# A change to a kernel

A Trainium2 kernel in raw Bass. Each change is traced through the code before it is run; then its result is given, and at the end why.

## The inputs

The reference program's inputs, by name, type and shape:

~~~text
x: float32 [1250, 1024]
src: int32 [20000]
dst: int32 [20000]
edge_weight: float32 [20000]
L0_gnn_wenc: float32 [500, 1024]
L0_gnn_benc: float32 [500]
L0_gnn_wdec: float32 [1024, 500]
L0_gnn_bdec: float32 [1024]
L0_gnn_conv_weight: float32 [500, 500]
L0_gnn_lin_weight: float32 [500, 500]
L0_ffn_rhs: float32 [1024, 1024]
L1_gnn_W1: float32 [1024, 512]
L1_gnn_b1: float32 [512]
L1_gnn_Wg: float32 [4, 1024, 1]
L1_gnn_bg: float32 [4, 1]
L1_ffn_W_r: float32 [1024, 1024]
L1_ffn_W_k: float32 [1024, 1024]
L1_ffn_W_v: float32 [1024, 1024]
L1_ffn_mu_r: float32 [1024]
L1_ffn_mu_k: float32 [1024]
~~~

## The kernel

This version passes the check below. Parts that the changes do not touch are left out, as marked.

~~~python
from contextlib import ExitStack
import concourse.bass as bass
from concourse import mybir
F32 = mybir.dt.float32
BF16 = mybir.dt.bfloat16
F32R = mybir.dt.float32r
I32 = mybir.dt.int32
I16 = mybir.dt.int16
ALU = mybir.AluOpType
ACT = mybir.ActivationFunctionType
AX = mybir.AxisListType
N, D, E = 1250, 1024, 20000
TN = 125
NT = N // TN
CH = E // TN
EMB = 500
MB = EMB // TN
KD = D // 128
H = 512
STEPS = 4
W = 25
NWIN = N // W
PADN = N + W
HALF = 512
MAGIC = float(3 << 22)
EPS = 1e-5
COLS = [(0, 418), (418, 416), (834, 416)]
PACK = 2048
RING = 5
PARTS = 3 * NT
SLOTS = 4
# ... lines 32 to 45 stand in the diff
        def sb(name, shape, dt=F32):
            return ctx.enter_context(nc.sbuf_tensor(name, shape, dt))
        arena_low = sb("arena_low", [128, SPLIT])
        arena_high = sb("arena_high", [128, ARENA - SPLIT])
        arena_base = nc.sbuf_base - 4 * ARENA
        def own(name, off, shape, dt=F32R):
            return nc.alloc_sbuf_tensor_at(name, shape, dt, offset=arena_base + 4 * off)
        def aligned(off):
            return -(-off // 8) * 8
        def at(off, n, rows=TN):
            if off + n <= SPLIT:
                return arena_low[0:rows, off:off + n]
            return arena_high[0:rows, off - SPLIT:off - SPLIT + n]
        def tiles(off, a, b, rows=TN):
            return at(off, a * b, rows).rearrange("p (a b) -> p a b", b=b)
        edges = tiles(0, 2 * NT, PADN)
        counts = edges[:, NT:2 * NT, :]
        X = tiles(0, NT, D)
        o_tail = NT * D
        raw2 = [at(o_tail + b * D, D, 128) for b in range(2)]
        xT = tiles(o_tail, KD, TN, 128)
        o_a = aligned(2 * NT * PADN)
# ... lines 68 to 75 left out
        state = own("state", o_b, [128, NT, H], F32)[0:TN]
        o_c = aligned(o_b + NT * H)
# ... lines 78 to 81 left out
        m_scratch = own("m_scratch", o_c, [128, RING, 4 * TN], F32)
        o_hi = aligned(o_c + RING * 4 * TN)
        o_lo = aligned(o_hi + RING * 4 * TN)
        m_hi = own("m_hi", o_hi, [128, RING, 4 * TN])
        m_lo = own("m_lo", o_lo, [128, RING, 4 * TN])
        diag = tiles(o_lo + RING * 4 * TN, NT, TN)
# ... lines 88 to 94 stand in the diff
        linw = tiles(o_e + 2 * D, MB, EMB)
        raw1 = [at(o_e + b * D, D, 128) for b in range(2)]
# ... lines 97 to 103 stand in the diff
        wg_row = [at(o_f + b * D, D) for b in range(2)]
        deg_sum_rows = at(o_f + 2 * D, N)
        first_counts = at(o_f + 2 * D, N // 2).bitcast(I16)
        def columns(i, k=1):
            return at(o_f + i * CH, k * CH)
        e_int = columns(0, 2).bitcast(I32).rearrange("p (a c) -> p a c", a=2)
        e_f = columns(2, 2).rearrange("p (a c) -> p a c", a=2)
        e_w = columns(4)
        w_part = columns(5, 3).rearrange("p (a c) -> p a c", a=3)
        src_lo, s0, s1, s2, key0, key = (columns(8 + i) for i in range(6))
        base_i = columns(14).bitcast(I32)
        extremes = at(o_d, 2 * CH).rearrange("p (a c) -> p a c", a=2)
        reduced = at(o_d + 2 * CH, 2 * CH).rearrange("p (a c) -> p a c", a=2)
# ... lines 117 to 139 stand in the diff
        iota = sb("iota", [128, NT * W], BF16)
        win_start = sb("win_start", [128, NWIN])
        st = sb("st", [128, 12])
# ... lines 143 to 159 left out
        mu = sb("mu", [128, 4, KD])
        ps = ctx.enter_context(nc.psum_tensor("ps", [128, 8, HALF], F32))
        def bank(i, n=HALF, rows=TN, o=0):
            return ps[0:rows, i, o:o + n]
        def tile_of(a, t):
            return a[:, bass.ds(t, 1), :].rearrange("p a d -> p (a d)")
        ld_edges, ld_enc, ld_conv, ld_lin, ld_dec = (sem("ld_edges"), sem("ld_enc"), sem("ld_conv"),
                                                       sem("ld_lin"), sem("ld_dec"))
        ld_x = [sem("ld_x0"), sem("ld_x1")]
        ld_X = [sem(f"ld_X{i}") for i in range(len(X_PARTS))]
        ld_raw1 = [sem("ld_raw1_0"), sem("ld_raw1_1")]
# ... lines 171 to 177 stand in the diff
        ln_var, ln_std, ln_step, ln_out = sem("ln_var"), sem("ln_std"), sem("ln_step"), sem("ln_out")
        turned, turned_out = sem("turned"), sem("turned_out")
        prep, prep_max, npass_set, window_set = sem("prep"), sem("prep_max"), sem("npass_set"), sem("window_set")
        hot_ready, chunk_sum, chunk_added, edges_done = (sem("hot_ready"), sem("chunk_sum"), sem("chunk_added"),
                                                         sem("edges_done"))
        deg_sum, deg_col, deg_root, dis_set = sem("deg_sum"), sem("deg_col"), sem("deg_root"), sem("dis_set")
        counts_set = sem("counts_set")
        mm, mm_out = sem("mm"), sem("mm_out")
        dec_mm, dec_out, xb_ready = sem("dec_mm"), sem("dec_out"), sem("xb_ready")
        rabs, rmax, rmax_all, rscale, rmul, rround, rq = (sem("rabs"), sem("rmax"), sem("rmax_all"), sem("rscale"), sem("rmul"),
                                                    sem("rround"), sem("rq"))
        q_step, q_turned, q_copied = sem("q_step"), sem("q_turned"), sem("q_copied")
        int_mm, int_scaled, x2_ready = sem("int_mm"), sem("int_scaled"), sem("x2_ready")
        g0_mm, g0_out, g0_added, dots = sem("g0_mm"), sem("g0_out"), sem("g0_added"), sem("dots")
        bias_set, diag_set, a_row, tanh_out = sem("bias_set"), sem("diag_set"), sem("a_row"), sem("tanh_out")
# ... lines 193 to 203 stand in the diff
        rhs_t = rhs.rearrange("(k p) n -> p k n", p=128)
        NG = 12 + NT + 12
        NM = STEPS * PARTS
        part_list = [(g, t0, cnt, s) for g, (t0, cnt) in enumerate(GROUPS) for s in range(NT)]
        block = ctx.enter_context(nc.Block())
        @block.sync
        def _(sp):
# ... lines 211 to 213 left out
            for t in range(NT):
                if t >= 2:
                    sp.wait_ge(ln_out, t - 1)
                sp.dma_start(xin[t % 2], x_t[:, t, :]).then_inc(ld_x[t % 2], 16)
# ... lines 218 to 225 stand in the diff
            sp.dma_start(linw, lin_t.rearrange("(k p) m -> p k m", p=TN)).then_inc(ld_lin, 16)
            sp.dma_start(bdec_row, bdec.partition_broadcast(TN)).then_inc(ld_bdec, 16)
            sp.wait_ge(mm, 12)
            sp.dma_start(wdec, wdec_t.rearrange("(k p) m -> p k m", p=TN)).then_inc(ld_dec, 16)
            sp.wait_ge(mm, 12 + NT)
            with sp.Fori(0, KD - 1, 2) as k:
                for b in range(2):
                    sp.wait_ge(rmax, k)
                    sp.dma_start(raw1[b], tile_of(rhs_t, k + b)).then_inc(ld_raw1[b], 16)
            sp.wait_ge(mm, NG)
            for i, (t0, k) in enumerate(X_PARTS):
                sp.dma_start(X[:, t0:t0 + k, :], x_t[:, t0:t0 + k, :]).then_inc(ld_X[i], 16)
            with sp.Fori(0, KD - 1, 2) as k:
                for b in range(2):
                    sp.wait_ge(rq, k)
                    sp.dma_start(raw2[b], tile_of(rhs_t, k + b)).then_inc(ld_raw2[b], 16)
# ... lines 242 to 244 left out
            sp.dma_start(b1_row, b1.partition_broadcast(TN)).then_inc(ld_b1, 16)
            sp.wait_ge(xb_ready, NT)
            sp.dma_start(wg_row[0], Wg[0].partition_broadcast(TN)).then_inc(ld_wg[0], 16)
# ... lines 248 to 268 stand in the diff
            pool.memset(ones[:], 1.0).then_inc(consts, 1)
            pool.memset(ident[:], 0.0).then_inc(consts, 1)
            pool.memset(identb[:], 0.0).then_inc(consts, 1)
            pool.wait_ge(consts, 4)
            for m in (ident, identb):
                pool.affine_select(out=m[:], in_=m[:], compare_op=ALU.not_equal, fill=1.0, base=0,
# ... lines 275 to 302 left out
            for t in range(NT):
# ... lines 304 to 306 left out
                pool.tensor_tensor(X[:, t, :], X[:, t, :], bdec_row, ALU.add).then_inc(xb_ready, 1)
                if t < KD:
                    pool.wait_ge(ld_raw2[t % 2], 16 * (t // 2 + 1))
                    pool.tensor_tensor(raw2[t % 2], raw2[t % 2], inv_row, ALU.mult).then_inc(rmul, 1)
            with pool.Fori(0, NT) as t:
# ... lines 312 to 331 stand in the diff
                dve.bn_stats(st[0:TN, 0:6], xt[:, 0:HALF]).then_inc(ln_step, 1)
                dve.bn_stats(st[0:TN, 6:12], xt[:, HALF:D]).then_inc(ln_step, 1)
                dve.wait_ge(ln_step, n * 3 + 2)
                dve.bn_aggr(mv[0:TN, :], st[0:TN, :]).then_inc(ln_var, 1)
                dve.wait_ge(ln_std, n + 1)
                dve.reciprocal(rstd[0:TN, :], std[0:TN, :]).then_inc(ln_step, 1)
                dve.wait_ge(ln_step, n * 3 + 3)
            def normalise(dst_ap, xt):
                dve.tensor_scalar(dst_ap, xt, mv[0:TN, 0:1], rstd[0:TN, :],
                                  ALU.subtract, ALU.mult).then_inc(ln_out, 1)
            dve.wait_ge(consts, 8)
            count = [0]
# ... lines 344 to 487 left out
            def integer_tile(t):
                if t > 2:
                    dve.wait_ge(dots, 2 * t - 4)
                for h in range(2):
# ... lines 492 to 498 left out
                    xh = X[:, t, h * HALF:(h + 1) * HALF]
# ... lines 500 to 528 left out
            def matrix_part(k, p):
                g, t0, cnt, s = part_list[p]
# ... lines 531 to 537 left out
            def new_state(k, g):
                t0, cnt = GROUPS[g]
                if k == 0 and g == 0:
                    dve.wait_ge(g0_added, NT)
                for t in range(t0, t0 + cnt):
                    if t < t0 + cnt - 1:
                        dve.wait_ge(g_mm, k * (NT - len(GROUPS)) + t - g + 1)
                    else:
                        dve.wait_ge(slot_free, k * PARTS + (g + 1) * NT)
                    dve.scalar_tensor_tensor(state[:, t, :], bank(t % 5), dis_c[0:TN, t:t + 1], state[:, t, :],
                                             ALU.mult, ALU.add).then_inc(g_out, 1)
            def next_inputs(k, g):
                t0, cnt = GROUPS[g]
# ... lines 551 to 560 left out
            for k in range(STEPS):
                for p in range(PARTS):
# ... lines 563 to 565 left out
                    if p == RING - 1 and k:
                        new_state(k - 1, 2)
                        next_inputs(k - 1, 2)
                    if p == NT + RING - 1:
                        new_state(k, 0)
                        next_inputs(k, 0)
# ... lines 572 to 616 stand in the diff
                act.wait_ge(ln_var, n + 1)
                act.activation(std[0:TN, :], mv[0:TN, 1:2], ACT.Sqrt, bias=eps[0:TN, :]).then_inc(ln_std, 1)
            act.wait_ge(consts, 8)
            for t in range(NT):
                root(t)
                for half in range(2):
                    act.wait_ge(turned, 2 * t + half + 1)
                    act.activation(xlnT[:, 4 * half:4 * half + 4, t * TN:(t + 1) * TN],
                                   bank(2 * (t % 2) + half, 4 * TN, 128).rearrange("p (k n) -> p k n", k=4),
                                   ACT.Copy).then_inc(turned_out, 1)
            def weigh(c, b, i):
                act.wait_ge(plain_ready, i + 1)
                for p in range(2):
                    last = act.activation(lo_hot[:, b, p, 0:TN], lo_hot[:, b, 3, 0:TN], ACT.Copy,
                                          scale=w_part[:, p, bass.ds(c, 1)])
                last.then_inc(part01_ready, 1)
            def group_out(n):
                act.wait_ge(mm, n + 1)
                if n < 12:
                    c0, cn = COLS[n // MB]
# ... lines 637 to 680 left out
            def x_copy(t):
                for half in range(2):
                    act.wait_ge(g0_mm, t)
                    act.wait_ge(turned, 2 * NT + 2 * t + half + 1)
                    act.activation(xT[:, 4 * half:4 * half + 4, :],
                                   bank(2 + half, 4 * TN, 128).rearrange("p (k n) -> p k n", k=4),
                                   ACT.Copy).then_inc(turned_out, 1)
            act.wait_ge(rq, KD)
            root(2 * NT)
            with act.Fori(0, NT - 1) as t:
# ... lines 691 to 696 stand in the diff
                    act.wait_ge(slot_free, k * PARTS + p - RING + 1)
                act.wait_ge(m_set, k * PARTS + p + 1)
                act.activation(m_hi[0:TN, p % RING, m], m_scratch[0:TN, p % RING, m], ACT.Copy).then_inc(hi_set, 1)
            def step(k, first):
                for p, (g, t0, cnt, s) in enumerate(part_list):
                    if g == 0:
                        if not first:
                            act.wait_ge(g_out, k * NT + s - NT + 1)
                            act.wait_ge(slot_free, k * PARTS + s - NT + 1)
                        act.activation(g_hi[0:TN, s, :], state[:, s, :], ACT.Copy,
                                       scale=dis_c[0:TN, s:s + 1]).then_inc(g_hi_set, 1)
# ... lines 708 to 712 left out
                    if p >= RING or not first:
                        act.wait_ge(lo_set, k * PARTS + p - RING + 1)
                    act.activation(m_scratch[0:TN, p % RING, 0:cnt * TN], bank(5 + g, cnt * TN), ACT.Tanh,
                                   bias=bias_b[0:TN, k * NT + s:k * NT + s + 1]).then_inc(tanh_out, 1)
                    if p:
                        high_part(k, p - 1, first)
                high_part(k, PARTS - 1, first)
# ... lines 720 to 772 stand in the diff
                for half in range(2):
                    for k in range(4):
                        f = 4 * half + k
                        t = pe.transpose(bank(banks[half], TN, 128, k * TN), tile[:, f * 128:(f + 1) * 128],
                                         ident[0:TN, 0:TN])
                    t.then_inc(done, 1)
            pe.wait_ge(consts, 8)
            for t in range(NT):
                b = t % 2
                pe.wait_ge(ln_out, t + 1)
# ... lines 783 to 794 left out
            def dense_product(i):
                if i < 12 * KD:
                    n, k = divmod(i, KD)
                    c0, cn = COLS[n // MB]
# ... lines 799 to 804 left out
                    last = pe.matmul(bank(n % 4, cn), wenc[:, k, m * TN:(m + 1) * TN],
# ... lines 806 to 808 left out
                else:
# ... lines 810 to 816 left out
                    last = pe.matmul(bank(n % 4, EMB), hT[:, k, t * TN:(t + 1) * TN], convw[:, k, :],
# ... lines 818 to 834 left out
            def degrees():
                pe.wait_ge(deg_rows, NT - 1)
                for t in range(NT):
                    last = pe.matmul(bank(4, 1, TN, t), deg_sum_rows[:, t * TN:(t + 1) * TN], ones[0:TN, 0:1],
# ... lines 839 to 843 left out
            for m in range(MB):
                for i, (c0, cn) in enumerate(COLS):
# ... lines 846 to 851 left out
                    for k in range(MB):
                        last = pe.matmul(bank(n % 4, cn), linw[:, k, m * TN:(m + 1) * TN], hT[:, k, c0:c0 + cn],
# ... lines 854 to 868 left out
            for t in range(NT):
                for h in range(2):
                    if t >= 2:
                        pe.wait_ge(dec_out, 2 * (t - 2) + h + 1)
                    for k in range(MB):
                        last = pe.matmul(bank(2 * (t % 2) + h), houtT[:, k, t * TN:(t + 1) * TN],
# ... lines 875 to 879 left out
            def integer_product(t):
                pe.wait_ge(q_copied, t + 1)
                pe.wait_ge(int_scaled, 2 * t)
                for h in range(2):
                    for k in range(KD):
                        lhs = qT[:, bass.ds(t, 1), k, :].rearrange("p t n -> p (t n)")
                        last = pe.matmul(bank(h), lhs, qR[:, k, h * HALF:(h + 1) * HALF],
                                         start=(k == 0), stop=(k == KD - 1))
                    last.then_inc(int_mm, 1)
            def graph_input(t):
                pe.wait_ge(turned_out, 2 * NT + 2 * t + 2)
                pe.wait_ge(g0_out, t)
                for k in range(KD):
                    last = pe.matmul(bank(4), xT[:, k, :], w1[:, k, :], start=(k == 0), stop=(k == KD - 1))
# ... lines 894 to 911 left out
            def target_row(k, g, first):
                t0, cnt = GROUPS[g]
# ... lines 914 to 916 left out
                for d in range(cnt):
                    last = pe.matmul(bank(5 + g, TN, TN, d * TN), ones[0:TN, 0:TN], diag[:, t0 + d, :],
                                     start=True, stop=True, skip_group_check=True)
                last.then_inc(a_row, 1)
            def group_sums(k, g, first):
                t0, cnt = GROUPS[g]
                for s in range(NT):
# ... lines 924 to 927 left out
                    for d in range(cnt):
# ... lines 929 to 932 left out
                        for i, (lhs, rhs_s) in enumerate(((m_hi, g_hi), (m_hi, g_lo), (m_lo, g_hi))):
                            last = pe.matmul(bank(t % 5), lhs[0:TN, slot, m], rhs_s[0:TN, s, :],
# ... lines 935 to 943 left out
            with pe.Fori(1, STEPS) as k:
                target_row(k, 0, False)
                group_sums(k - 1, 2, False)
                target_row(k, 1, False)
                group_sums(k, 0, False)
# ... lines 949 to 998 stand in the diff
    import numpy as np
    import concourse.bacc as bacc
    from concourse.bass_utils import run_bass_kernel_spmd
    def chunks(a):
# ... lines 1003 to 1008 stand in the diff
        "wdec_t": np.asarray(L0_gnn_wdec).T, "bdec": L0_gnn_bdec,
# ... lines 1010 to 1016 stand in the diff
    nc = bacc.Bacc("TRN2", target_bir_lowering=False, num_devices=1)
    args = {k: nc.dram_tensor(f"in_{k}", v.shape, mybir.dt.from_np(v.dtype), kind="ExternalInput").ap()
            for k, v in arrays.items()}
    args["out"] = nc.dram_tensor("out_x", (N, D), F32, kind="ExternalOutput").ap()
# ... lines 1021 to 1023 left out
~~~

## The check

Each version is built for the chip and then run in the instruction-level simulator with its race detector on. The run must end, and the outputs must be finite and agree with the reference within bounds. A version can fail by a data race, a semaphore race, a deadlock, NaN or inf, wrong values, a read of memory that it has not written, or a refusal by the build. The simulator fills memory that was never written with NaN and refuses most reads of bytes that still belong to an earlier tile.

## Change 1, to the kernel above

~~~diff
--- before.py
+++ after.py
@@ -32,14 +32,22 @@
 DENSE = 3 * MB * KD + NT * MB
 X_PARTS = [(0, 1), (1, 2), (3, 7)]
 GROUPS = [(0, 4), (4, 4), (8, 2)]
-PAIRS = NT // 2
-PN = 2 * TN
+HALVES = 2
+HT = NT // HALVES
+HN = HT * TN
+BLOCKS = 3 * KD
+HP = HN + 1
+HGROUPS = [(0, 314), (314, 312)]
+REAL = [(0, 314), (314, 311)]
+OPERAND = [0, 1, 1, 0]
+MIX_AT = {5: (0, 1, 2), 6: (3, 4, 5), 7: (6, 7)}
+STORES = [(0, 4), (4, 6), (6, 8)]
 ARENA = 52360
 SPLIT = 35744
 def group_end(n):
     return KD * min(n + 1, 12) + MB * max(n + 1 - 12, 0)
 def build(nc, x, src, dst, edge_w, wenc_t, benc, wdec_t, bdec, conv, lin_t, rhs, W1, b1, Wg, bg,
-          Wr_t, Wk_t, Wv_t, mu_r, mu_k, out):
+          W_ffn, mu_r, mu_k, out):
     with ExitStack() as ctx:
         def sem(name):
             return ctx.enter_context(nc.semaphore(name))
@@ -88,7 +96,7 @@
         o_d = o_c + KD * H
         hT = tiles(o_d, MB, N)
         qR = at(o_d, KD * D // 2, 128).bitcast(BF16).rearrange("p (k n) -> p k n", k=KD)
-        o_e = o_d + NT * H
+        o_e = aligned(o_d + NT * H)
         xin = [at(o_e + b * D, D) for b in range(2)]
         y = [at(o_e + (2 + b) * D, D) for b in range(2)]
         convw = tiles(o_e, MB, EMB)
@@ -97,7 +105,7 @@
         qtile = at(o_e, D // 2).bitcast(BF16)
         b1_row = at(o_e, H)
         tmp = [at(o_e + D + b * H, H) for b in range(2)]
-        o_f = o_e + 4 * D
+        o_f = aligned(o_e + 4 * D)
         bdec_row = at(o_f, D)
         rs_row = at(o_f + D, D, 128)
         inv_row = at(o_f + 2 * D, D, 128)
@@ -117,23 +125,24 @@
         as_bf16 = at(o_d + 4 * CH, CH // 2).bitcast(BF16)
         lo_hot = at(o_e + 2 * D, SLOTS * 252).bitcast(BF16).rearrange("p (b a s) -> p b a s", b=SLOTS, a=4)
         win_hot = at(o_e + 2 * D + SLOTS * 252, SLOTS * 125).bitcast(BF16).rearrange("p (b w) -> p b w", b=SLOTS)
-        wk_off = [o_tail, o_tail + D] + [o_c + 6604 + i * D for i in range(3)] + \
-                 [o_e + 2 * D, o_e + 3 * D, o_f + 2 * D]
-        wk = [at(o, D, 128) for o in wk_off]
-        o_l = o_tail + 2 * D
-        wr = tiles(o_l, KD, D, 128)
-        wv = tiles(o_l + KD * D, KD, D, 128)
-        o_m = o_l + 2 * KD * D
-        xl = tiles(o_m, KD, PN + 1, 128)
-        xkT = tiles(o_m + 2008, KD, PN, 128)
-        xrT = tiles(o_m + 4008, KD, PN, 128)
-        kact = tiles(o_c, KD, PN, 128)
-        gate = [at(o_c + 2000 + b * D, D) for b in range(2)]
-        yl = [at(o_c + 4048 + b * D, D) for b in range(2)]
-        mixt = [at(o_c + 6096 + b * PN, PN, 128) for b in range(2)]
-        last_col = at(o_c + 6596, KD, 128)
-        prod = tmp
-        assert o_m + 6008 <= SPLIT and wk_off[4] + D <= o_e + D and o_f + 3 * D <= ARENA
+        w_raw = [own(f"w_raw{b}", o_tail + b * D, [128, D], F32) for b in range(2)]
+        o_xop = [aligned(o_tail + 2 * D), o_a]
+        x_hi = [own(f"x_hi{b}", o_xop[b], [128, KD, HP]) for b in range(2)]
+        x_lo = [own(f"x_lo{b}", aligned(o_xop[b] + KD * HP), [128, KD, HP]) for b in range(2)]
+        o_mixed = aligned(o_xop[0] + 2 * KD * HP)
+        mixed = [at(o_mixed + b * HP, HP, 128) for b in range(2)]
+        o_w = [aligned(NT * PADN + NT * N // 2 + NT * H), aligned(o_f + 2 * D + 2 * HN - D)]
+        w_hi = [own(f"w_hi{b}", aligned(o_e + 2 * D) + b * D, [128, D]) for b in range(2)]
+        w_lo = [own(f"w_lo{b}", o_w[b], [128, D]) for b in range(2)]
+        xl = tiles(o_c, KD, HN + 1, 128)
+        gates = tiles(o_c + KD * (HN + 1), KD, HN, 128)
+        o_mixt = o_c + KD * (2 * HN + 1)
+        mixt = [at(o_mixt + b * HN, HN, 128) for b in range(2)]
+        yl = at(o_f, D)
+        prod = [at(o_f + D + b * HN, HN, 128) for b in range(2)]
+        assert o_mixed + 2 * HP <= o_w[0] and o_w[0] + D <= o_a
+        assert o_xop[1] + 2 * KD * HP <= SPLIT and o_mixt + 2 * HN <= o_e + 2 * D
+        assert aligned(o_e + 2 * D) + 2 * D <= o_f and o_w[1] + D <= ARENA
         ident = sb("ident", [128, 128])
         identb = sb("identb", [128, 128], BF16)
         ones = sb("ones", [128, 128])
@@ -171,7 +180,7 @@
         ld_raw2 = [sem("ld_raw2_0"), sem("ld_raw2_1")]
         ld_w1, ld_b1, ld_small, ld_bdec = sem("ld_w1"), sem("ld_b1"), sem("ld_small"), sem("ld_bdec")
         ld_wg = [sem("ld_wg0"), sem("ld_wg1")]
-        ld_wk, ld_wr, ld_wv = sem("ld_wk"), sem("ld_wr"), sem("ld_wv")
+        ld_block = [sem("ld_block0"), sem("ld_block1")]
         consts = sem("consts")
         matrices_zero, plain_ready, part01_ready, part2_ready, deg_rows = (
             sem("matrices_zero"), sem("plain_ready"), sem("part01_ready"), sem("part2_ready"), sem("deg_rows"))
@@ -193,11 +202,15 @@
         m_set, hi_set, lo_set, g_hi_set, g_lo_set = (sem("m_set"), sem("hi_set"), sem("lo_set"), sem("g_hi_set"),
                                                      sem("g_lo_set"))
         slot_free, g_mm, g_out, x3_ready = sem("slot_free"), sem("g_mm"), sem("g_out"), sem("x3_ready")
-        mu_set, part_mix, mix_k, mix_r = sem("mu_set"), sem("part_mix"), sem("mix_k"), sem("mix_r")
-        last_kept, pair_turned, pair_copied, col_set = (sem("last_kept"), sem("pair_turned"), sem("pair_copied"),
-                                                        sem("col_set"))
-        k_mm, k_relu, k_sq = sem("k_mm"), sem("k_relu"), sem("k_sq")
-        r_mm, r_out, v_mm, v_prod, y_out = sem("r_mm"), sem("r_out"), sem("v_mm"), sem("v_prod"), sem("y_out")
+        mu_set, part_mix, mix_set, x_hi_set, x_lo_set = (sem("mu_set"), sem("part_mix"), sem("mix_set"),
+                                                         sem("x_hi_set"), sem("x_lo_set"))
+        half_turned, half_copied, col_set = sem("half_turned"), sem("half_copied"), sem("col_set")
+        zero_col = sem("zero_col")
+        w_hi_set, w_lo_set, block_mm = sem("w_hi_set"), sem("w_lo_set"), sem("block_mm")
+        relu_set = sem("relu_set")
+        gate_set, act_set, act_hi_set, act_lo_set = (sem("gate_set"), sem("act_set"), sem("act_hi_set"),
+                                                     sem("act_lo_set"))
+        prod_set, turned_back, y_out = sem("prod_set"), sem("turned_back"), sem("y_out")
         stored = sem("stored")
         x_t = x.rearrange("(t p) d -> p t d", p=TN)
         out_t = out.rearrange("(t p) d -> p t d", p=TN)
@@ -218,8 +231,8 @@
             sp.dma_start(wenc, wenc_t.rearrange("(k p) m -> p k m", p=128)).then_inc(ld_enc, 16)
             sp.dma_start(benc_c[0:TN, :], benc).then_inc(ld_enc, 16)
             sp.dma_start(bg_row[0:TN, :], bg.partition_broadcast(TN)).then_inc(ld_small, 16)
-            sp.dma_start(mu[:, 0, :], mu_k).then_inc(ld_small, 16)
-            sp.dma_start(mu[:, 1, :], mu_r).then_inc(ld_small, 16)
+            sp.dma_start(mu[:, 0, :], mu_r).then_inc(ld_small, 16)
+            sp.dma_start(mu[:, 1, :], mu_k).then_inc(ld_small, 16)
             sp.wait_ge(ln_out, NT)
             sp.dma_start(convw, conv.rearrange("(k p) m -> p k m", p=TN)).then_inc(ld_conv, 16)
             sp.wait_ge(edges_done, 1)
@@ -248,21 +261,27 @@
             sp.wait_ge(int_scaled, 2 * NT)
             sp.dma_start(wg_row[1], Wg[1].partition_broadcast(TN)).then_inc(ld_wg[1], 16)
             sp.wait_ge(g0_out, NT)
-            for k in (0, 1, 5, 6, 7):
-                sp.dma_start(wk[k], Wk_t[k * 128:(k + 1) * 128, :]).then_inc(ld_wk, 16)
+            for b in range(2):
+                sp.dma_start(w_raw[b][:], W_ffn[b]).then_inc(ld_block[b], 16)
             for k in range(2, STEPS):
                 sp.wait_ge(dots, 2 * NT * (k - 1))
                 sp.dma_start(wg_row[k % 2], Wg[k].partition_broadcast(TN)).then_inc(ld_wg[k % 2], 16)
-            sp.wait_ge(slot_free, NM)
-            sp.wait_ge(g_out, STEPS * NT)
-            for k in (2, 3, 4):
-                sp.dma_start(wk[k], Wk_t[k * 128:(k + 1) * 128, :]).then_inc(ld_wk, 16)
-            sp.dma_start(wr, Wr_t.rearrange("(k p) m -> p k m", p=128)).then_inc(ld_wr, 16)
-            sp.dma_start(wv, Wv_t.rearrange("(k p) m -> p k m", p=128)).then_inc(ld_wv, 16)
-            with sp.Fori(0, NT) as t:
-                sp.wait_ge(y_out, 2 * t + 2)
-                sp.dma_start(tile_of(out_t, t), tile_of(X, t)).then_inc(stored, 16)
-            sp.wait_ge(stored, 16 * NT)
+            def load_weights(half, first):
+                with sp.Fori(first, BLOCKS - 1, 2) as i:
+                    for b in range(2):
+                        sp.wait_ge(w_lo_set, half * BLOCKS + i + b - 1)
+                        sp.dma_start(w_raw[b][:], W_ffn[bass.ds(i + b, 1)].rearrange("a p m -> p (a m)")
+                                     ).then_inc(ld_block[b], 16)
+            def store(half, d0, d1):
+                sp.wait_ge(y_out, 2 * (half * KD + d1))
+                nodes, columns = slice(half * HT, (half + 1) * HT), slice(d0 * 128, d1 * 128)
+                sp.dma_start(out_t[:, nodes, columns], X[:, nodes, columns]).then_inc(stored, 16)
+            load_weights(0, 2)
+            load_weights(1, 0)
+            store(0, 0, KD)
+            for d0, d1 in STORES:
+                store(1, d0, d1)
+            sp.wait_ge(stored, 16 * (1 + len(STORES)))
         @block.gpsimd
         def _(pool):
             pool.memset(eps[:], EPS).then_inc(consts, 1)
@@ -312,20 +331,31 @@
                 pool.wait_ge(g0_out, t + 1)
                 xt = X[:, bass.ds(t, 1), 0:H].rearrange("p a d -> p (a d)")
                 pool.tensor_tensor(xt, xt, tile_of(state, t), ALU.add).then_inc(g0_added, 1)
-            with pool.Fori(0, STEPS) as k:
-                for p, (g, t0, cnt, s) in enumerate(part_list):
-                    m = slice(0, cnt * TN)
-                    pool.wait_ge(hi_set, k * PARTS + p + 1)
-                    pool.tensor_tensor(m_lo[0:TN, p % RING, m], m_scratch[0:TN, p % RING, m],
-                                       m_hi[0:TN, p % RING, m].bitcast(F32), ALU.subtract).then_inc(lo_set, 1)
-            with pool.Fori(0, NT) as t:
+            def low_part(k, p):
+                m = slice(0, part_list[p][2] * TN)
+                pool.wait_ge(hi_set, k * PARTS + p + 1)
+                pool.tensor_tensor(m_lo[0:TN, p % RING, m], m_scratch[0:TN, p % RING, m],
+                                   m_hi[0:TN, p % RING, m].bitcast(F32), ALU.subtract).then_inc(lo_set, 1)
+            def low_weights(i, b):
+                pool.wait_ge(w_hi_set, i + 1)
+                pool.tensor_tensor(w_lo[b][:], w_raw[b][:], w_hi[b][:].bitcast(F32), ALU.subtract).then_inc(w_lo_set, 1)
+            def add_state(t):
                 pool.wait_ge(g_out, (STEPS - 1) * NT + t + 1)
-                xt = X[:, bass.ds(t, 1), H:D].rearrange("p a d -> p (a d)")
-                pool.tensor_tensor(xt, xt, tile_of(state, t), ALU.add).then_inc(x3_ready, 1)
-            with pool.Fori(0, PAIRS) as c:
-                for d in range(KD):
-                    pool.wait_ge(k_relu, c * KD + d + 1)
-                    pool.tensor_tensor(kact[:, d, :], kact[:, d, :], kact[:, d, :], ALU.mult).then_inc(k_sq, 1)
+                pool.tensor_tensor(X[:, t, H:D], X[:, t, H:D], state[:, t, :], ALU.add).then_inc(x3_ready, 1)
+            with pool.Fori(0, STEPS - 1) as k:
+                for p in range(PARTS):
+                    low_part(k, p)
+            for b in range(2):
+                low_weights(b, b)
+            for p in range(PARTS):
+                low_part(STEPS - 1, p)
+                if NT + RING < p <= NT + RING + 4:
+                    add_state(p - NT - RING - 1)
+            for t in range(4, NT):
+                add_state(t)
+            with pool.Fori(2, HALVES * BLOCKS - 1, 2) as i:
+                for b in range(2):
+                    low_weights(i + b, b)
         @block.vector
         def _(dve):
             def stats(xt, n):
@@ -572,45 +602,87 @@
                     if p == 2 * NT + RING - 1:
                         new_state(k, 1)
                 next_inputs(k, 1)
-            new_state(STEPS - 1, 2)
-            dve.wait_ge(x3_ready, NT)
             dve.tensor_scalar(mu[:, 2:4, :], mu[:, 0:2, :], -1.0, 1.0, ALU.mult, ALU.add).then_inc(mu_set, 1)
-            dve.memset(last_col, 0.0).then_inc(last_kept, 1)
-            def pair_norm(c):
-                for b in range(2):
-                    xt = X[:, 2 * c + b, :]
-                    stats(xt, 2 * c + b + 3 * NT)
-                    dve.wait_ge(pair_turned, 4 * c)
-                    normalise(yl[b], xt)
-            def pair_mix(c):
-                for i, (mixed, ready) in enumerate(((xkT, mix_k), (xrT, mix_r))):
-                    if i == 0:
-                        dve.wait_ge(k_mm, KD * c)
-                    else:
-                        dve.wait_ge(r_mm, 4 * c)
-                    for k in range(KD):
-                        dve.wait_ge(part_mix, 2 * KD * c + i * KD + k + 1)
-                        dve.scalar_tensor_tensor(mixed[:, k, :], xl[:, k, 1:PN + 1], mu[:, i, k:k + 1],
-                                                 mixt[k % 2], ALU.mult, ALU.add).then_inc(ready, 1)
-            def pair_out(c):
-                for b in range(2):
-                    for h in range(2):
-                        n = 4 * c + 2 * b + h
-                        dve.wait_ge(v_mm, n + 1)
-                        dve.wait_ge(r_out, n + 1)
-                        dve.wait_ge(y_out, 4 * c + max(2 * b + h - 1, 0))
-                        dve.tensor_tensor(prod[h], bank(6 + h), gate[b][:, h * HALF:(h + 1) * HALF],
-                                          ALU.mult).then_inc(v_prod, 1)
-                        dve.wait_ge(v_prod, n + 1)
-                        xh = X[:, 2 * c + b, h * HALF:(h + 1) * HALF]
-                        dve.tensor_tensor(xh, xh, prod[h], ALU.add).then_inc(y_out, 1)
-            pair_norm(0)
-            pair_mix(0)
-            for c in range(PAIRS - 1):
-                pair_norm(c + 1)
-                pair_mix(c + 1)
-                pair_out(c)
-            pair_out(PAIRS - 1)
+            def last_norm(c):
+                dve.wait_ge(x3_ready, c + 1)
+                stats(X[:, c, :], c + 3 * NT)
+                if c:
+                    dve.wait_ge(half_turned, 2 * c)
+                normalise(yl, X[:, c, :])
+            def mix(m):
+                which, k = m // KD % 2, m % KD
+                dve.wait_ge(part_mix, m + 1)
+                if m >= 2:
+                    dve.wait_ge(x_lo_set, m - 1)
+                dve.scalar_tensor_tensor(mixed[m % 2][:, 0:HN], xl[:, k, 1:HN + 1], mu[:, which, k:k + 1], mixt[m % 2],
+                                         ALU.mult, ALU.add).then_inc(mix_set, 1)
+            def low_mix(m):
+                k, b = m % KD, OPERAND[m // KD]
+                dve.wait_ge(x_hi_set, m + 1)
+                dve.tensor_tensor(x_lo[b][:, k, :], mixed[m % 2], x_hi[b][:, k, :].bitcast(F32),
+                                  ALU.subtract).then_inc(x_lo_set, 1)
+            def low_act(j):
+                d, (c0, cn), b = j // 2 % KD, HGROUPS[j % 2], j // (2 * KD)
+                dve.wait_ge(act_hi_set, j + 1)
+                dve.tensor_tensor(x_lo[b][:, d, c0:c0 + cn], mixed[j % 2][:, 0:cn],
+                                  x_hi[b][:, d, c0:c0 + cn].bitcast(F32), ALU.subtract).then_inc(act_lo_set, 1)
+            def add_back(n):
+                half, d = divmod(n, KD)
+                dve.wait_ge(turned_back, n + 1)
+                col = slice(d * 128, (d + 1) * 128)
+                for t0, cnt, b in ((0, 4, 4), (4, HT - 4, 5)):
+                    xt = X[:, half * HT + t0:half * HT + t0 + cnt, col]
+                    dve.tensor_tensor(xt, xt, bank(b, cnt * 128).rearrange("p (t f) -> p t f", t=cnt),
+                                      ALU.add).then_inc(y_out, 1)
+            for c in range(HT):
+                last_norm(c)
+                if c == 0:
+                    new_state(STEPS - 1, 2)
+            dve.wait_ge(slot_free, NM)
+            dve.wait_ge(lo_set, NM)
+            dve.memset(xl[:, :, 0:1], 0.0).then_inc(col_set, 1)
+            for b in range(2):
+                dve.memset(mixed[b][:, HN:HP], 0.0).then_inc(zero_col, 1)
+            for m in range(KD):
+                mix(m)
+                if m:
+                    low_mix(m - 1)
+            low_mix(KD - 1)
+            for half in range(HALVES):
+                base = half * BLOCKS
+                for d in range(KD):
+                    m = (2 * half + 1) * KD + d
+                    mix(m)
+                    low_mix(m)
+                first = half * 2 * KD
+                for j in range(first, first + 2 * KD):
+                    dve.wait_ge(relu_set, j + 1)
+                    relu = mixed[j % 2][:, 0:HGROUPS[j % 2][1]]
+                    dve.tensor_tensor(relu, relu, relu, ALU.mult).then_inc(act_set, 1)
+                    if j > first:
+                        low_act(j - 1)
+                low_act(first + 2 * KD - 1)
+                for d in range(KD):
+                    n = half * KD + d
+                    if half == 0 and d < HT:
+                        last_norm(HT + d)
+                    if half == 0:
+                        for k in MIX_AT.get(d, ()):
+                            if k == 0:
+                                dve.wait_ge(act_lo_set, 2 * KD)
+                            mix(2 * KD + k)
+                            low_mix(2 * KD + k)
+                    for g, (c0, cn) in enumerate(REAL):
+                        dve.wait_ge(block_mm, 2 * (base + 2 * KD + d) + g + 1)
+                        if d == 0:
+                            dve.wait_ge(gate_set, 2 * KD * (half + 1))
+                        if n >= 2:
+                            dve.wait_ge(turned_back, n - 1)
+                        dve.tensor_tensor(prod[n % 2][:, c0:c0 + cn], bank(2 * (d % 2) + g, cn, 128),
+                                          gates[:, d, c0:c0 + cn], ALU.mult).then_inc(prod_set, 1)
+                    if d:
+                        add_back(n - 1)
+                add_back(half * KD + KD - 1)
         @block.scalar
         def _(act):
             def root(n):
@@ -691,6 +763,11 @@
                 root(t + 2 * NT + 1)
                 x_copy(t)
             x_copy(NT - 1)
+            def high_weights(i):
+                if i >= 2:
+                    act.wait_ge(block_mm, 2 * (i - 1))
+                act.wait_ge(ld_block[i % 2], 16 * (i // 2 + 1))
+                act.activation(w_hi[i % 2][:], w_raw[i % 2][:], ACT.Copy).then_inc(w_hi_set, 1)
             def high_part(k, p, first):
                 m = slice(0, part_list[p][2] * TN)
                 if p >= RING or not first:
@@ -720,53 +797,95 @@
             act.wait_ge(g0_out, NT)
             for k in range(STEPS):
                 step(k, k == 0)
-            def pair_copy(c):
-                for b in range(2):
-                    for half in range(2):
-                        act.wait_ge(pair_turned, 4 * c + 2 * b + half + 1)
-                        act.activation(xl[:, 4 * half:4 * half + 4, 1 + b * TN:1 + (b + 1) * TN],
-                                       bank(2 * b + half, 4 * TN, 128).rearrange("p (k n) -> p k n", k=4),
-                                       ACT.Copy).then_inc(pair_copied, 1)
-                act.wait_ge(last_kept, c + 1)
-                act.activation(xl[:, :, 0], last_col, ACT.Copy).then_inc(col_set, 1)
-            def mix_terms(c):
-                act.wait_ge(pair_copied, 4 * c + 4)
-                act.wait_ge(col_set, c + 1)
-                for i, ready in enumerate((mix_k, mix_r)):
-                    for k in range(KD):
-                        if k >= 2:
-                            act.wait_ge(ready, KD * c + k - 1)
-                        elif i == 1:
-                            act.wait_ge(mix_k, KD * c + KD)
+                if k == 0:
+                    for b in range(2):
+                        high_weights(b)
+            def half_copy(c):
+                j = c % HT
+                for i in range(2):
+                    act.wait_ge(half_turned, 2 * c + i + 1)
+                    act.activation(xl[:, 4 * i:4 * i + 4, 1 + j * TN:1 + (j + 1) * TN],
+                                   bank(6 + i, 4 * TN, 128).rearrange("p (k n) -> p k n", k=4),
+                                   ACT.Copy).then_inc(half_copied, 1)
+            def mix_term(m):
+                which, k = m // KD % 2, m % KD
+                if m >= 2:
+                    act.wait_ge(mix_set, m - 1)
+                act.activation(mixt[m % 2], xl[:, k, 0:HN], ACT.Copy,
+                               scale=mu[:, 2 + which, k:k + 1]).then_inc(part_mix, 1)
+            def high_mix(m):
+                k, b = m % KD, OPERAND[m // KD]
+                act.wait_ge(mix_set, m + 1)
+                act.activation(x_hi[b][:, k, :], mixed[m % 2], ACT.Copy).then_inc(x_hi_set, 1)
+            root(3 * NT)
+            act.wait_ge(slot_free, NM)
+            act.wait_ge(lo_set, NM)
+            for c in range(HT):
+                if c + 1 < HT:
+                    root(3 * NT + c + 1)
+                half_copy(c)
+            act.wait_ge(mu_set, 1)
+            act.wait_ge(zero_col, 2)
+            act.wait_ge(col_set, 1)
+            act.wait_ge(half_copied, 2 * HT)
+            for m in range(KD):
+                mix_term(m)
+                if m:
+                    high_mix(m - 1)
+            high_mix(KD - 1)
+            for half in range(HALVES):
+                base = half * BLOCKS
+                for d in range(KD):
+                    if base + d:
+                        high_weights(base + d + 1)
+                    mix_term((2 * half + 1) * KD + d)
+                    if d == 0:
+                        if half == 0:
+                            act.wait_ge(x3_ready, NT)
                         else:
-                            act.wait_ge(mix_r, KD * c)
-                        act.activation(mixt[k % 2], xl[:, k, 0:PN], ACT.Copy,
-                                       scale=mu[:, 2 + i, k:k + 1]).then_inc(part_mix, 1)
-                act.wait_ge(mix_r, KD * c + KD)
-                act.activation(last_col, xl[:, :, PN], ACT.Copy).then_inc(last_kept, 1)
-            def pair_out(c):
-                act.wait_ge(v_mm, 4 * c)
+                            act.wait_ge(block_mm, 2 * BLOCKS)
+                            act.wait_ge(y_out, 2 * KD)
+                    high_mix((2 * half + 1) * KD + d)
+                    for g, (c0, cn) in enumerate(REAL):
+                        act.wait_ge(block_mm, 2 * (base + d) + g + 1)
+                        act.activation(gates[:, d, c0:c0 + cn], bank(2 * (d % 2) + g, cn, 128),
+                                       ACT.Sigmoid).then_inc(gate_set, 1)
+                first = half * 2 * KD
+                def high_act(j):
+                    d, (c0, cn) = j // 2 % KD, HGROUPS[j % 2]
+                    act.wait_ge(act_set, j + 1)
+                    act.activation(x_hi[half][:, d, c0:c0 + cn], mixed[j % 2][:, 0:cn],
+                                   ACT.Copy).then_inc(act_hi_set, 1)
+                for j in range(first, first + 2 * KD):
+                    if j % 2 == 0:
+                        high_weights(base + KD + (j - first) // 2 + 1)
+                    act.wait_ge(block_mm, 2 * (base + KD) + j - first + 1)
+                    if j < first + 2:
+                        act.wait_ge(x_lo_set, (2 * half + 2) * KD)
+                    else:
+                        act.wait_ge(act_lo_set, j - 1)
+                    cn = HGROUPS[j % 2][1]
+                    act.activation(mixed[j % 2][:, 0:cn], bank(j % 4, cn, 128), ACT.Relu).then_inc(relu_set, 1)
+                    if j > first:
+                        high_act(j - 1)
+                high_act(first + 2 * KD - 1)
                 for d in range(KD):
-                    act.wait_ge(k_mm, KD * c + d + 1)
-                    act.activation(kact[:, d, :], bank(d % 4, PN, 128), ACT.Relu).then_inc(k_relu, 1)
-                act.wait_ge(v_prod, 4 * c)
-                for b in range(2):
-                    for h in range(2):
-                        act.wait_ge(r_mm, 4 * c + 2 * b + h + 1)
-                        act.activation(gate[b][:, h * HALF:(h + 1) * HALF], bank(4 + h),
-                                       ACT.Sigmoid).then_inc(r_out, 1)
-            for b in range(2):
-                root(3 * NT + b)
-            act.wait_ge(mu_set, 1)
-            pair_copy(0)
-            mix_terms(0)
-            with act.Fori(0, PAIRS - 1) as c:
-                for b in range(2):
-                    root(3 * NT + 2 * c + 2 + b)
-                pair_out(c)
-                pair_copy(c + 1)
-                mix_terms(c + 1)
-            pair_out(PAIRS - 1)
+                    if half == 0 and d < HT:
+                        root(3 * NT + HT + d)
+                    if base + 2 * KD + d + 1 < HALVES * BLOCKS:
+                        high_weights(base + 2 * KD + d + 1)
+                    if half == 0:
+                        if d == 0:
+                            act.wait_ge(mix_set, 2 * KD)
+                            act.activation(xl[:, :, 0], xl[:, :, HN], ACT.Copy).then_inc(col_set, 1)
+                            act.wait_ge(col_set, 2)
+                        if d < HT:
+                            half_copy(HT + d)
+                        for k in MIX_AT.get(d, ()):
+                            if k == 0:
+                                act.wait_ge(half_copied, 4 * HT)
+                            mix_term(2 * KD + k)
+                            high_mix(2 * KD + k)
         @block.tensor
         def _(pe):
             def turn(tile, banks, done):
@@ -949,50 +1068,63 @@
                 target_row(k, 2, False)
                 group_sums(k, 1, False)
             group_sums(STEPS - 1, 2, False)
-            def turn_pair(c):
-                for b in range(2):
-                    pe.wait_ge(ln_out, 2 * c + 3 * NT + b + 1)
-                    turn(yl[b], (2 * b, 2 * b + 1), pair_turned)
-            def pair_products(c, more):
-                pe.wait_ge(pair_copied, 4 * c + 4)
+            def turn_half(c):
+                pe.wait_ge(ln_out, c + 3 * NT + 1)
+                if c:
+                    pe.wait_ge(half_copied, 2 * c)
+                turn(yl, (6, 7), half_turned)
+            def block(i, b, operand, bank_free, ready):
+                pe.wait_ge(w_lo_set, i + 1)
+                for g, (c0, cn) in enumerate(HGROUPS):
+                    pe.wait_ge(*bank_free(g))
+                    for k in range(KD):
+                        if ready:
+                            pe.wait_ge(*ready(k, g))
+                        w = slice(k * 128, (k + 1) * 128)
+                        for j, (lhs, rhs_s) in enumerate(((w_hi, x_hi), (w_hi, x_lo), (w_lo, x_hi))):
+                            last = pe.matmul(bank(2 * b + g, cn, 128), lhs[b][:, w],
+                                             rhs_s[operand][:, k, c0:c0 + cn],
+                                             start=(k == 0 and j == 0), stop=(k == KD - 1 and j == 2))
+                    last.then_inc(block_mm, 1)
+            def blocks(base, operand, out, count, before, ready):
+                for d in range(2):
+                    block(base + d, d, operand, lambda g: before(d, g), ready if d == 0 else None)
+                with pe.Fori(2, KD - 1, 2) as d:
+                    for b in range(2):
+                        block(base + d + b, b, operand, lambda g: (out, count + 2 * (d + b - 2) + g + 1), None)
+            def turn_back(n):
+                pe.wait_ge(prod_set, 2 * n + 2)
+                if n:
+                    pe.wait_ge(y_out, 2 * n)
+                for t in range(HT):
+                    last = pe.transpose(bank(4 + t // 4, 128, TN, (t % 4) * 128),
+                                        prod[n % 2][:, t * TN:(t + 1) * TN], ident[:, :])
+                last.then_inc(turned_back, 1)
+            pe.wait_ge(tanh_out, NM)
+            for c in range(HT):
+                turn_half(c)
+            for half in range(HALVES):
+                base, count = half * BLOCKS, half * 2 * KD
+                def banks_before(d, g):
+                    if half == 0:
+                        return g_out, STEPS * NT
+                    return prod_set, count - 3 + 2 * d + g
+                blocks(base, half, gate_set, count, banks_before,
+                       lambda k, g: (x_lo_set, half * 2 * KD + k + 1))
+                blocks(base + KD, 1 - half, relu_set, count, lambda d, g: (gate_set, count + 2 * (KD - 2 + d) + g + 1),
+                       lambda k, g: (x_lo_set, (half * 2 + 1) * KD + k + 1))
                 for d in range(KD):
-                    if d >= 4:
-                        pe.wait_ge(k_relu, KD * c + d - 3)
-                    for k in range(KD):
-                        if d == 0:
-                            pe.wait_ge(mix_k, KD * c + k + 1)
-                        last = pe.matmul(bank(d % 4, PN, 128), wk[k][:, d * 128:(d + 1) * 128], xkT[:, k, :],
-                                         start=(k == 0), stop=(k == KD - 1))
-                    last.then_inc(k_mm, 1)
-                for b in range(2):
-                    for h in range(2):
-                        pe.wait_ge(r_out, 4 * c + max(2 * b + h - 1, 0))
-                        for k in range(KD):
-                            if b == 0 and h == 0:
-                                pe.wait_ge(mix_r, KD * c + k + 1)
-                            last = pe.matmul(bank(4 + h), xrT[:, k, b * TN:(b + 1) * TN],
-                                             wr[:, k, h * HALF:(h + 1) * HALF], start=(k == 0), stop=(k == KD - 1))
-                        last.then_inc(r_mm, 1)
-                if more:
-                    pe.wait_ge(k_relu, KD * c + KD)
-                    turn_pair(c + 1)
-                for b in range(2):
-                    for h in range(2):
-                        pe.wait_ge(v_prod, 4 * c + max(2 * b + h - 1, 0))
-                        for d in range(KD):
-                            if b == 0 and h == 0:
-                                pe.wait_ge(k_sq, KD * c + d + 1)
-                            last = pe.matmul(bank(6 + h), kact[:, d, b * TN:(b + 1) * TN],
-                                             wv[:, d, h * HALF:(h + 1) * HALF], start=(d == 0), stop=(d == KD - 1))
-                        last.then_inc(v_mm, 1)
-            pe.wait_ge(g_out, STEPS * NT)
-            turn_pair(0)
-            pe.wait_ge(ld_wk, 16 * KD)
-            pe.wait_ge(ld_wr, 16)
-            pe.wait_ge(ld_wv, 16)
-            with pe.Fori(0, PAIRS - 1) as c:
-                pair_products(c, True)
-            pair_products(PAIRS - 1, False)
+                    def value_banks(g):
+                        if d < 2:
+                            return relu_set, count + 2 * (KD - 2 + d) + g + 1
+                        return prod_set, count + 2 * (d - 2) + g + 1
+                    block(base + 2 * KD + d, d % 2, half, value_banks,
+                          (lambda k, g: (act_lo_set, count + 2 * k + g + 1)) if d == 0 else None)
+                    if d:
+                        turn_back(half * KD + d - 1)
+                    if half == 0 and d < HT:
+                        turn_half(HT + d)
+                turn_back(half * KD + KD - 1)
 def kernel(x, src, dst, edge_weight, L0_gnn_wenc, L0_gnn_benc, L0_gnn_wdec, L0_gnn_bdec, L0_gnn_conv_weight,
            L0_gnn_lin_weight, L0_ffn_rhs, L1_gnn_W1, L1_gnn_b1, L1_gnn_Wg, L1_gnn_bg, L1_ffn_W_r, L1_ffn_W_k,
            L1_ffn_W_v, L1_ffn_mu_r, L1_ffn_mu_k):
@@ -1003,6 +1135,8 @@
         return np.asarray(a).reshape(CH, TN).T
     def blocks(a, p):
         return np.asarray(a).reshape(-1, p).T
+    def output_blocks(w):
+        return np.asarray(w).reshape(KD, 128, KD, 128).transpose(0, 3, 2, 1).reshape(KD, 128, D)
     arrays = {
         "x": x, "src": chunks(src), "dst": chunks(dst), "edge_w": chunks(edge_weight),
         "wenc_t": np.asarray(L0_gnn_wenc).T, "benc": blocks(L0_gnn_benc, TN),
@@ -1010,7 +1144,7 @@
         "conv": L0_gnn_conv_weight, "lin_t": np.asarray(L0_gnn_lin_weight).T, "rhs": L0_ffn_rhs,
         "W1": L1_gnn_W1, "b1": L1_gnn_b1, "Wg": np.asarray(L1_gnn_Wg).reshape(STEPS, 2 * H),
         "bg": np.asarray(L1_gnn_bg).reshape(STEPS),
-        "Wr_t": np.asarray(L1_ffn_W_r).T, "Wk_t": np.asarray(L1_ffn_W_k).T, "Wv_t": np.asarray(L1_ffn_W_v).T,
+        "W_ffn": np.concatenate([output_blocks(w) for w in (L1_ffn_W_r, L1_ffn_W_k, L1_ffn_W_v)]),
         "mu_r": blocks(L1_ffn_mu_r, 128), "mu_k": blocks(L1_ffn_mu_k, 128),
     }
     arrays = {k: np.ascontiguousarray(v) for k, v in arrays.items()}
~~~

### Trace

1. The hunks in order.
- Constants: HN=625, HP=626, HGROUPS, REAL, OPERAND, MIX_AT, STORES.
- `o_e`, `o_f` become aligned. New arena places: `w_raw`, `x_hi`, `x_lo`, `mixed`, `w_hi`, `w_lo`, `xl`, `gates`, `mixt`, `yl`, `prod`.
- Semaphores: `ld_block`, `block_mm`, `mix_set`, `x_hi_set`, `x_lo_set`, `act_*`, `turned_back` and others replace the pair set.
- SP: mu rows swapped, weight stream, four stores.
- Pool: `low_part`, `low_weights`, `add_state`. DVE, ACT, PE: half-based final layer, banks 0-3 products, 4-5 turn back, 6-7 turn.
- Host: `W_ffn` of 24 blocks replaces three matrices.

2. Addresses, in 4-byte words. o_tail=10240, so `w_raw` is 10240-12288. `x_hi[0]` is 12288-17296, `x_lo[0]` 17296-22304, `mixed` 22304-23556. `o_w[0]`=12750+6250+5120=24120, so `w_lo[0]` ends at 25144, below o_a=25504. `x_hi[1]` is 25504-30512, `x_lo[1]` 30512-35520, inside SPLIT=35744. The lines that set o_b are left out. With 5120 words at o_a, o_b=30624 and o_c=35744=SPLIT. Then o_e=44960, `w_hi` 47008-49056, o_f=49056, `prod` ends 51330, `w_lo[1]` 51336-52360, exactly ARENA. The asserts demand this same fit, and the arena has not grown.

3. Are old users gone before these bytes are written? `x_hi[0]`, `mixed` and `xl` cover step-phase operands and m buffers. ACT and DVE both wait `slot_free, NM` and `lo_set, NM`; that covers PE reads and pool reads, and transitively the DVE reads that built each part. `x_lo[1]` covers `state`, which pool still reads for `add_state`. ACT waits `x3_ready, NT` before `high_mix(8)`, and DVE's `x_lo[1]` write waits `x_hi_set, 9`. Closed. `mixt` covers `tmp`, DVE scratch; ACT writes it after `col_set`, later in the DVE queue. Whatever may live at 24120-25144 during the steps is named only in left-out lines.

4. The weight ring. SP loads block 2 into `w_raw[0]` after `w_lo_set` 1, block 3 after 2; block 24 waits 23, which is block 22's low part. ACT `high_weights(i)` waits `block_mm, 2 * (i - 1)`, meaning blocks 0..i-2 are complete; pool follows through `w_hi_set`. ACT calls: 0,1 after step 0; 2..8, 9..16, 17..24 in half 0; 25..32, 33..40, 41..47 in half 1. Each index occurs once and 48 is skipped. Pool runs 0,1 and then 2..47. SP's second pass indexes `W_ffn` 0..23. `ld_block` thresholds 16*(i//2+1) match, with one load in flight per semaphore.

5. Operand choice. `OPERAND`: m 0-7 to 0, 8-15 to 1, 16-23 to 1, 24-31 to 0. PE receptance uses `half`, key `1 - half`, value `half`. All agree. mu 0 is now r, and `which`=0 for m 0-7. Squares enter `x_hi[half]` only after `block_mm` 2*(base+8)+1, so receptance reads are over. Mix 16 comes after key blocks (32 counted by j=15). Mix 24 waits `block_mm` 48.

6. `mixed` slots. `mix(m)` waits `x_lo_set, m - 1`, so slot m-2 was split. Relu j=first and first+1 wait 16 or 32 splits; later ones wait `act_lo_set, j - 1`, the split of j-2. `mix(16)` waits `act_lo_set` 16. Column 625 is zeroed once; mix writes 0:625 and relu at most 314, so `high_mix` over 626 columns reads written bytes. `zero_col` 2 orders ACT behind it.

7. PSUM banks. Receptance 0,1 wait `g_out` 40; d=2,g=0 waits `gate_set` 1. Key d=0 waits `gate_set` 13, the sigmoid of d=6,g=0. Relu reads `bank(j % 4)`, and 2*(d%2)+g gives the same bank. Value d=0 waits `relu_set` 13, d=2 `prod_set` 1. Half 1 d=0,g=0 waits 16-3=13, the product of n=6. Banks 4-5: `turn_back(n)` waits `y_out, 2 * n`. Banks 6-7: first turn waits `tanh_out, NM`, later `half_copied, 2 * c`. The Trainium skill says any two engines in one bank and quadrant collide; every change of engine here has a wait.

8. Could the first norms lock? DVE `last_norm(0)` waits `x3_ready` 1 from pool after p=16; `new_state(3, 0)` was at DVE p=14's successor, before part 16 was supplied. Correction: it is at p == 14, since NT+RING-1=14; the order holds all the more. Pool reaches `add_state(8)` and needs group 2, which DVE issues after `last_norm(0)`. That norm needs ACT `root(30)`, placed before ACT's NM waits; step 3 does not need pool beyond p=29. `last_norm(1)` needs `half_turned` 2, from PE after `ln_out` 31. No cycle.

9. Value phase of half 0, d=0. ACT `root(35)`, `high_weights(17)` on `block_mm` 32, `mix_set` 16, column carry, `half_copy(5)`. PE: block 16, then `turn_half(5)` on `ln_out` 36. DVE: norm 5, then products. Middle, d=3: DVE `last_norm(8)` waits `half_turned` 16, from `turn_half(7)` in PE's d=2 pass, whose `turn_back(1)` needs `prod_set` 4, made in DVE d=1. At d=5 ACT mixes 16-18 after `half_copied` 20. DVE mixes before its product, while PE block 21 needs `w_lo_set` 22, already fed at ACT d=4. Last, d=7: `high_weights(24)` waits 46. It drains, and `turn_back(7)` meets `y_out` 14.

10. Does the column carry read the right data? `xl[:, :, 0]` takes `xl[:, :, HN]`, node 624, after all 16 mixes; `col_set` 2 comes before `half_copy(9)` overwrites column 625. `col_set` has two incrementing engines, but ACT waited for 1 before adding the second.

11. `gates` in half 1: ACT waits `y_out, 2 * KD`, so every product of half 0 has been read. `prod` reuse waits `turned_back, n - 1`. `add_back` writes tiles 0-4 while stats read 5-9. Stores wait `y_out` 16, then 24, 28, 32, and touch only finished columns.

12. Weights layout: [do, po, ki, pi] transposed (0,3,2,1) gives pi on partitions and ki*128+po along the row, as `lhs[b][:, w]` expects. Columns 314 and 312 fit a bank. Outputs are [features, nodes], turned by [128,125] transposes into 125 rows; slots 4 and 1 match `add_back`. Engines are legal: pool touches only SBUF, and DVE products read one PSUM input.

13. Weighing. No printed line yields a fault. The riskiest access is the write of `x_lo[1]` over `state`, closed by `act.wait_ge(x3_ready, NT)` before `high_mix`. Remaining doubt lies in left-out placements near 24120 and in the total of semaphores. The forecast is that the version passes.

Verdict before the run: it passes the check (chance of passing: 82 in 100).

### Result

The version passed the check.

## Why change 1 passed

A near version was refused by the build:

~~~text
AssertionError: scalar_tensor_tensor: in0 and in1 cannot both be in PSUM; an instruction reads at most one non-scalar input from PSUM (copy one to SBUF first)
  line 1139, in kernel: build(nc, **args)
  line 355, in build: @block.vector
  line 658, in _: dve.scalar_tensor_tensor(mixed[j % 2][:, 0:HGROUPS[j % 2][1]], k_sum, 0.0, k_sum, ALU.max,
~~~

From that version to this one (the hunks that bear on the fault; 7 others are left out):

~~~diff
--- before.py
+++ after.py
@@ -204,5 +206,7 @@
                                                          sem("x_hi_set"), sem("x_lo_set"))
         half_turned, half_copied, col_set = sem("half_turned"), sem("half_copied"), sem("col_set")
+        zero_col = sem("zero_col")
         w_hi_set, w_lo_set, block_mm = sem("w_hi_set"), sem("w_lo_set"), sem("block_mm")
+        relu_set = sem("relu_set")
         gate_set, act_set, act_hi_set, act_lo_set = (sem("gate_set"), sem("act_set"), sem("act_hi_set"),
                                                      sem("act_lo_set"))
@@ -650,12 +657,7 @@
                 first = half * 2 * KD
                 for j in range(first, first + 2 * KD):
-                    dve.wait_ge(block_mm, 2 * (base + KD) + j - first + 1)
-                    if j > first + 1:
-                        dve.wait_ge(act_lo_set, j - 1)
-                    else:
-                        dve.wait_ge(x_lo_set, (2 * half + 2) * KD)
-                    k_sum = bank(j % 4, HGROUPS[j % 2][1], 128)
-                    dve.scalar_tensor_tensor(mixed[j % 2][:, 0:HGROUPS[j % 2][1]], k_sum, 0.0, k_sum, ALU.max,
-                                             ALU.mult).then_inc(act_set, 1)
+                    dve.wait_ge(relu_set, j + 1)
+                    relu = mixed[j % 2][:, 0:HGROUPS[j % 2][1]]
+                    dve.tensor_tensor(relu, relu, relu, ALU.mult).then_inc(act_set, 1)
                     if j > first:
                         low_act(j - 1)
@@ -843,15 +847,27 @@
                             act.wait_ge(y_out, 2 * KD)
                     high_mix((2 * half + 1) * KD + d)
-                    for g, (c0, cn) in enumerate(HGROUPS):
+                    for g, (c0, cn) in enumerate(REAL):
                         act.wait_ge(block_mm, 2 * (base + d) + g + 1)
                         act.activation(gates[:, d, c0:c0 + cn], bank(2 * (d % 2) + g, cn, 128),
                                        ACT.Sigmoid).then_inc(gate_set, 1)
-                for d in range(KD):
-                    high_weights(base + KD + d + 1)
-                    for g, (c0, cn) in enumerate(HGROUPS):
-                        j = 2 * (half * KD + d) + g
-                        act.wait_ge(act_set, j + 1)
-                        act.activation(x_hi[half][:, d, c0:c0 + cn], mixed[j % 2][:, 0:cn],
-                                       ACT.Copy).then_inc(act_hi_set, 1)
+                first = half * 2 * KD
+                def high_act(j):
+                    d, (c0, cn) = j // 2 % KD, HGROUPS[j % 2]
+                    act.wait_ge(act_set, j + 1)
+                    act.activation(x_hi[half][:, d, c0:c0 + cn], mixed[j % 2][:, 0:cn],
+                                   ACT.Copy).then_inc(act_hi_set, 1)
+                for j in range(first, first + 2 * KD):
+                    if j % 2 == 0:
+                        high_weights(base + KD + (j - first) // 2 + 1)
+                    act.wait_ge(block_mm, 2 * (base + KD) + j - first + 1)
+                    if j < first + 2:
+                        act.wait_ge(x_lo_set, (2 * half + 2) * KD)
+                    else:
+                        act.wait_ge(act_lo_set, j - 1)
+                    cn = HGROUPS[j % 2][1]
+                    act.activation(mixed[j % 2][:, 0:cn], bank(j % 4, cn, 128), ACT.Relu).then_inc(relu_set, 1)
+                    if j > first:
+                        high_act(j - 1)
+                high_act(first + 2 * KD - 1)
                 for d in range(KD):
                     if half == 0 and d < HT:
@@ -1096,10 +1112,10 @@
                 blocks(base, half, gate_set, count, banks_before,
                        lambda k, g: (x_lo_set, half * 2 * KD + k + 1))
-                blocks(base + KD, 1 - half, act_set, count, lambda d, g: (gate_set, count + 2 * (KD - 2 + d) + g + 1),
+                blocks(base + KD, 1 - half, relu_set, count, lambda d, g: (gate_set, count + 2 * (KD - 2 + d) + g + 1),
                        lambda k, g: (x_lo_set, (half * 2 + 1) * KD + k + 1))
                 for d in range(KD):
                     def value_banks(g):
                         if d < 2:
-                            return act_set, count + 2 * (KD - 2 + d) + g + 1
+                            return relu_set, count + 2 * (KD - 2 + d) + g + 1
                         return prod_set, count + 2 * (d - 2) + g + 1
                     block(base + 2 * KD + d, d % 2, half, value_banks,
~~~

The easiest place to break was the squared ReLU on the key product. The product lies in PSUM, and the square needs the same value as both inputs. This version has ScalarE evacuate it first: `act.activation(mixed[j % 2][:, 0:cn], bank(j % 4, cn, 128), ACT.Relu)`. VectorE, after `dve.wait_ge(relu_set, j + 1)`, then squares with `dve.tensor_tensor(relu, relu, relu, ALU.mult)`, where `relu` is a slice of `mixed`, in SBUF.

The near version passed `k_sum`, a `bank(...)` view, as both in0 and in1 of `scalar_tensor_tensor`. The build refused it with "in0 and in1 cannot both be in PSUM". The rule comes from the message. The Trainium skill's PSUM page also allows a VectorE instruction at most one tensor input from PSUM, and says a second is read as zeros with no error, so on a chip the square would likely be lost (not run).

Moving the reader to ScalarE also moved the waits. PE reuses banks on `relu_set` instead of `act_set`. `act_lo_set, j - 1` guards the `mixed` slot before the ReLU, and `act_set, j + 1` holds `high_act` until the square is done. The value product stays legal: one input is `bank(...)`, the other `gates` in SBUF.

The trace in hindsight. The forecast was right. Step 12, "DVE products read one PSUM input", comes closest to the deciding rule, but it never says that the square reads only `mixed`. Steps 6 and 7 close the slots and banks around it: `relu_set` 13 is j=12, bank 0, the bank that value block d=0, g=0 takes. Step 2 rested on an assumed `o_b`, and step 3 left 24120-25144 to left-out lines. The pass shows that the layout builds and that no race arises in the simulator; on the chip it stays not run. The semaphore-total doubt in step 13 is settled for the build.

To carry over. When an elementwise step on a matmul result is fused or moved to VectorE, count its non-scalar inputs in PSUM, counting the same operand twice if it is passed twice. If a copy to SBUF is added instead, follow each wait that frees the bank and the buffer to its new engine.
